# A change to a kernel

A Trainium2 kernel in raw Bass. Each change is traced through the code before it is run; then its result is given, and at the end why.

## The inputs

From the reference program:

~~~python
kernel_name = 'mk_gps_d2_gnn_r32_91c959'
~~~

The reference program's inputs, by name, type and shape:

~~~text
x: float32 [625, 256]
src: int32 [20625]
dst: int32 [20625]
edge_type_8: int32 [20625]
edge_weight1: float32 [20625, 1]
L0_gnn_basis: float32 [4, 256, 256]
L0_gnn_comp: float32 [8, 4]
L0_gnn_loop_weight: float32 [256, 256]
L0_gnn_bias_param: float32 [256]
L0_mix_Wq: float32 [256, 256]
L0_mix_bq: float32 [256]
L0_mix_Wk: float32 [256, 256]
L0_mix_bk: float32 [256]
L0_mix_Wv: float32 [256, 256]
L0_mix_bv: float32 [256]
L0_mix_Wo: float32 [256, 256]
L0_mix_bo: float32 [256]
L0_mix_W1: float32 [256, 1024]
L0_mix_b1: float32 [1024]
L0_mix_W2: float32 [1024, 256]
L0_mix_b2: float32 [256]
L0_mix_ln1_g: float32 [256]
L0_mix_ln1_b: float32 [256]
L0_mix_ln2_g: float32 [256]
L0_mix_ln2_b: float32 [256]
L0_ffn_Wr: float32 [256, 8]
L0_ffn_br: float32 [8]
L0_ffn_ln_g: float32 [8, 256]
L0_ffn_ln_b: float32 [8, 256]
L0_ffn_W1: float32 [8, 256, 1024]
L0_ffn_b1: float32 [8, 1024]
L0_ffn_W2: float32 [8, 1024, 256]
L0_ffn_b2: float32 [8, 256]
L1_gnn_W_bases: float32 [256, 128]
L1_gnn_W_comb: float32 [256, 96]
L1_gnn_b_comb: float32 [96]
L1_gnn_conv_bias: float32 [256]
L1_gnn_gn_weight: float32 [256]
L1_gnn_gn_bias: float32 [256]
L1_gnn_gn_mean_scale: float32 [256]
L1_mix_W_qk: float32 [2, 256, 256]
L1_mix_b_qk: float32 [2, 256]
L1_mix_W_v: float32 [256, 256]
L1_mix_b_v: float32 [256]
L1_mix_gamma: float32 [256]
L1_mix_beta: float32 [256]
L1_ffn_Wr: float32 [256, 64]
L1_ffn_br: float32 [64]
L1_ffn_W1: float32 [64, 256, 512]
L1_ffn_b1: float32 [64, 512]
L1_ffn_W2: float32 [64, 512, 256]
L1_ffn_b2: float32 [64, 256]
~~~

## The kernel

This version passes the check below. Parts that the changes do not touch are left out, as marked.

~~~python
from contextlib import ExitStack
import concourse.bass as bass
from concourse import mybir
F32 = mybir.dt.float32
BF16 = mybir.dt.bfloat16
I32 = mybir.dt.int32
U32 = mybir.dt.uint32
F16 = mybir.dt.float16
ALU = mybir.AluOpType
ACT = mybir.ActivationFunctionType
AX = mybir.AxisListType
N = 625
TP = 125
NT = N // TP
D = 256
KD = D // 128
NP = N + 1
# ... lines 18 to 25 left out
E1, H1 = 64, 512
DB = 128
NH, NK, FH = 8, 12, 32
CAP = 64
NBLK = E0 + (2 * N - E0) // 128
NFULL = 14
SPARE = E1 * CAP
GC = 3
EG = EC // GC
WIN = 16
OW = 5
NW = -(-N // WIN)
NPAD = NW * WIN
# ... lines 39 to 42 left out
TCOL = 256
PARTS = ((0, 2), (2, 4), (4, 5))
# ... lines 45 to 54 left out
EPS = 1e-5
# ... lines 56 to 62 left out
class Chain:
    def __init__(self, eng, sem):
        self.eng, self.sem, self.n, self.off = eng, sem, 0, None
    def mark(self, ins):
        self.n += 1
        ins.then_inc(self.sem, 1)
    def wait(self):
        self.eng.wait_ge(self.sem, self.n if self.off is None else self.off + self.n)
    def done(self, ins):
        self.mark(ins)
        self.wait()
# ... lines 74 to 78 left out
def gps_kernel(nc, a):
    with ExitStack() as ctx:
# ... lines 81 to 84 left out
        ps = ctx.enter_context(nc.psum_tensor("ps", [128, 8, 512], F32))
        iota_f = sb("iota_f", [128, 128])
        iota16 = sb("iota16", [128, NPAD], F16)
        ident = sb("ident", [128, 128])
        identb = sb("identb", [128, 128], BF16)
        headmask = sb("headmask", [128, 128])
        ones = sb("ones", [128, 128])
# ... lines 92 to 118 left out
        arena = sb("arena", [128, 6144 + 5 * NT * NPAD])
# ... lines 120 to 135 left out
        wr1 = sb("wr1", [128, KD, E1])
# ... lines 137 to 139 left out
        xn = sb("xn", [TP, NT, D])
        xnT = sb("xnT", [128, KD, NP])
        turned2 = sb("turned2", [128, 2 * KD * NP])
        xT2 = turned2[:, 0:KD * NP].rearrange("p (c n) -> p c n", c=KD)
        ya = sb("ya", [TP, NT, D])
        yb_all = sb("yb", [128, NT, D])
        yb = yb_all[0:TP]
        stats = sb("stats", [TP, NT, 6])
        mv = sb("mv", [TP, NT, 2])
        rstd = sb("rstd", [TP, NT])
# ... lines 150 to 164 left out
        picks = sb("picks", [TP, 3 * NT * E1 + 3 * NT * 8])
# ... lines 166 to 183 left out
        gmean = tmpf[:, 0:D]
# ... lines 185 to 191 left out
        nodeid = sb("nodeid", [TP, NT])
        slotf = sb("slotf", [TP, NT, 2])
        fits = sb("fits", [TP, NT, 2])
# ... lines 195 to 197 left out
        rowf = sb("rowf", [TP, NT, 2])
        over = sb("over", [TP, 1])
        overi = sb("overi", [TP, 1], I32)
# ... lines 201 to 271 left out
        spot_f, spot_blk, spot_low, who_p, who_t = (picks[:, k * 2 * NT:(k + 1) * 2 * NT] for k in range(5))
        step128 = picks[:, 10 * NT:10 * NT + E1 // 2]
# ... lines 274 to 278 left out
        ew = [[arena[:, at:at + 2048].rearrange("p (e n) -> p e n", e=2) for at in pair] for pair in EW_AT]
# ... lines 280 to 284 left out
        lst = tmpf[:, 2 * D:2 * D + 6 * KD].rearrange("p (c n) -> p c n", c=KD)
        lmv = tmpf[:, 2 * D + 6 * KD:2 * D + 8 * KD].rearrange("p (c n) -> p c n", c=KD)
        lrs = tmpf[:, 2 * D + 8 * KD:2 * D + 9 * KD]
        lval = flat[0:TP, 1920:1920 + NT * D].rearrange("p (t d) -> p t d", t=NT)
# ... lines 289 to 294 stand in the diff
        btab = nc.dram_tensor("btab", [N, DB], F32, kind="Internal")
        xn_rows = [nc.dram_tensor(f"xn_rows{i}", [2 * N, D], F32, kind="Internal") for i in range(2)]
        fys = nc.dram_tensor("fys", [2 * N + NBLK * 128, D], F32, kind="Internal")
        ys = nc.dram_tensor("ys", [2 * N + SPARE, D], F32, kind="Internal")
# ... lines 299 to 304 left out
        dchain, rest_zero, pchain = sem("dve_step"), sem("rest_zero"), sem("pool_step")
# ... lines 306 to 329 left out
        var_ready, rstd_ready = sem("var_ready"), sem("rstd_ready")
        norm_ready = sem("norm_ready")
        tr_mm, tr_copied = sem("tr_mm"), sem("tr_copied")
# ... lines 333 to 338 left out
        r_mm, r_out, r_pre, r_exp = sem("r_mm"), sem("r_out"), sem("r_pre"), sem("r_exp")
        c_mm, c_out = sem("c_mm"), sem("c_out")
        mx_mm, mx_out, mx_kept = sem("mx_mm"), sem("mx_out"), sem("mx_kept")
        l_mm, l_out, l_pre, l_exp = sem("l_mm"), sem("l_out"), sem("l_pre"), sem("l_exp")
# ... lines 343 to 368 left out
        def row(name, parts=TP):
            return rows[0:parts, ROWS.index(name), :]
# ... lines 371 to 404 left out
        def block_steps(eng, step, b0, b1, done=0):
# ... lines 406 to 414 left out
        def blocks_wanted(eng):
            eng.wait_ge(blk_ready, 1)
            return eng.value_load(nblocks[0:1, 0:1], min_val=0, max_val=NBLK)
        def either(eng, more, most, all_):
            with eng.If(more > NFULL):
                all_()
                eng.nop()
# ... lines 422 to 427 stand in the diff
        turns = {}
        bases_kept = len(PROJECT_AT)
        @block.sync
        def _(sp):
            sp.dma_start(x[:, :, :], node_major(a["x"])).then_inc(ld_x, 16)
            for w, name in enumerate(("src", "dst", "edge_type_8")):
# ... lines 434 to 497 left out
            sp.wait_ge(norm_ready, 4)
            for k in range(2):
                sp.dma_start(node_major(xn_rows[0].ap()[k * N:(k + 1) * N, :]), xn[:, :, :]).then_inc(xn_stored, 16)
# ... lines 501 to 526 left out
            def every():
# ... lines 528 to 530 left out
                sp.wait_ge(b_y, NBLK)
                for q in range(2):
                    sp.wait_ge(fy_stored[q], 16 * ((NBLK + 1 - q) // 2))
# ... lines 534 to 584 left out
            sp.wait_ge(c_out, 16)
# ... lines 586 to 616 left out
        def _(pool):
# ... lines 618 to 623 left out
            pool.tensor_copy(identb[:, :], ident[:, :]).then_inc(consts_ready, 1)
# ... lines 625 to 636 left out
            pool.memset(ones[:, :], 1.0).then_inc(consts_ready, 1)
# ... lines 638 to 647 left out
            def scatter_rows(results, src, col, sem_):
                pool.indirect_dma_start(results.ap(), bass.IndirectOffsetOnAxis(ap=goes[:, col:col + 1], axis=0), src,
                                        None, bounds_check=2 * N - 1, oob_is_err=False).then_inc(sem_, 16)
# ... lines 651 to 727 left out
        def _(pe):
            pe.wait_ge(consts_ready, 4)
            ntr = [0]
            def turn(src, ready, count, b0=0):
                pe.wait_ge(ready, count)
                for j in range(KD):
                    for t in range(NT):
                        bk, off = (b0 + j, t * TP) if t < 4 else (b0 + 2, j * TP)
                        m = pe.transpose(ps[:, bk, off:off + TP], src[:, t, j * 128:(j + 1) * 128],
                                         ident[0:TP, 0:TP])
                m.then_inc(tr_mm, 1)
                ntr[0] += 1
            def turned():
                pe.wait_ge(tr_copied, ntr[0])
            def keep_running(n, bank):
                for _ in range(n):
                    pe.matmul(ps[:, bank, :], zerob[:, 0:128], zerob[:, :], start=True, stop=True)
# ... lines 745 to 763 left out
            pe.matmul(ps[0:EP, 3, 0:EG], ones[0:1, 0:EP], glow, start=True, stop=True).then_inc(ed_mm, 1)
# ... lines 765 to 804 left out
            def turn_vectors():
# ... lines 806 to 811 left out
                m.then_inc(tr_mm, 1)
# ... lines 813 to 845 left out
            def mixed_turn(j):
                pe.wait_ge(m_out, 17)
                pe.wait_ge(norm_ready, 2)
# ... lines 849 to 853 left out
                m.then_inc(tr_mm, 1)
# ... lines 855 to 882 left out
            def aggregate(part, i):
                t0, t1 = PARTS[part]
# ... lines 885 to 911 left out
            def window_sums(s, u, first):
                for t in range(NT):
                    at = s * 1536 + t * TCOL
# ... lines 915 to 931 left out
            def wide_groups():
                pe.sem_inc(e_used, 1)
# ... lines 934 to 942 left out
                pe.sem_inc(flushed, EG - NW)
                for at, piece in order:
                    piece()
            spread = pe.value_load(wide[0:1, 0:1], min_val=0, max_val=E)
            counts = ntr[0], nm[0]
# ... lines 948 to 950 left out
            with pe.Else():
                ntr[0], nm[0] = counts
                narrow_groups()
                pe.nop()
# ... lines 955 to 966 stand in the diff
                for s in range(s0, s1):
                    for n0, n1 in ((0, 512), (512, N)):
                        m = pe.matmul(ps[0:TP, 3 + n0 // 512, 0:n1 - n0], ones[0:TP, 0:TP], adjT[:, s, n0:n1],
                                      start=(s == 0), stop=(s == NT - 1))
                if s1 == NT:
                    m.then_inc(p_mm, 1)
            def ranks():
                pe.wait_ge(p_out, 1)
                pe.matmul(ps[0:TP, 3, 8:8 + NT], tri[:, :], cnt[:, :], start=True, stop=False, skip_group_check=True)
                for s in range(NT - 1):
                    pe.matmul(ps[0:TP, 3, 8 + s + 1:8 + NT], ones[0:TP, 0:TP],
# ... lines 978 to 981 left out
            def slots(ne):
                pe.wait_ge(r_out, moe["r"])
# ... lines 984 to 989 left out
                m.then_inc(r_mm, 1)
# ... lines 991 to 1002 left out
            def bias_turn(ne):
                pe.wait_ge(r_out, moe["r"])
# ... lines 1005 to 1007 left out
                m.then_inc(r_mm, 1)
                moe["r"] += 1
            def bias_products(ne, b2):
                pe.wait_ge(r_out, moe["r"])
# ... lines 1012 to 1101 left out
            def every():
                most()
                run_blocks(NFULL, NBLK)
                pe.wait_ge(b_y_out, NBLK)
# ... lines 1106 to 1115 left out
            def cproduct(m):
                nc_[0] += 1
                m.then_inc(c_mm, 1)
            def project_tiles():
# ... lines 1120 to 1122 left out
                for t in range(NT):
                    pe.wait_ge(norm_ready, 5 + t)
# ... lines 1125 to 1127 left out
                    m.then_inc(tr_mm, 1)
                    ntr[0] += 1
                    pe.wait_ge(tr_copied, ntr[0])
                    if t >= 2:
                        pe.wait_ge(c_out, t - 1)
# ... lines 1133 to 1146 left out
            def neighbour_sums(t):
                pe.wait_ge(c_out, 6 if t < 2 else 6 + t - 1)
# ... lines 1149 to 1154 left out
            def attend_queries():
                pe.wait_ge(ld_lw, 48)
                pe.wait_ge(c_out, 11)
# ... lines 1158 to 1196 left out
            def messages(b):
# ... lines 1198 to 1208 left out
                else:
# ... lines 1210 to 1212 left out
                    for j in range(4):
                        m = pe.transpose(ps[:, 6 + b % 2, j * 128:(j + 1) * 128],
                                         fetched[i][:, 4 * h + j, :], ident[:, :])
                m.then_inc(msg_mm, 1)
            def turn_runs(b):
                pe.wait_ge(run_step, b + 1)
                if b >= 2:
                    pe.wait_ge(run_out, b - 1)
                for r in range(0, edges_in(b), 128):
# ... lines 1222 to 1227 stand in the diff
            with pe.If(slow > 0):
                project_tiles()
                pe.wait_ge(c_out, NT)
                turned_bases()
                for t in range(NT):
# ... lines 1233 to 1249 left out
                for t in range(NT):
                    with pe.Fori(0, TP // 5) as i:
                        for u in range(5):
                            pe.wait_ge(mx_out, i * 5 + max(t * TP + u, 1))
# ... lines 1254 to 1256 left out
                            pe.matmul(ps[:, b0 + 1, 0:N - 512], row_, maskb[:, t, 512:N], start=True,
                                      stop=True).then_inc(mx_mm, 1)
                pe.wait_ge(mx_kept, N // 5)
                for t in range(NT):
# ... lines 1261 to 1266 stand in the diff
                project_tiles()
                pe.wait_ge(split_ready, 1)
                for b in range(NMB):
                    messages(b)
                    if b >= 2:
# ... lines 1272 to 1285 left out
                    if b == 15:
                        attend_lambda()
                    if b == 20:
                        attend_result()
# ... lines 1290 to 1313 stand in the diff
            place(E1 // 2, 2)
            keep_running(18, 5)
            def turn_rows(s):
                pe.wait_ge(xe_loaded[s % 4], 16 * (s // 4 + 1))
                if s >= 2:
                    pe.wait_ge(s_xT_out, s - 1)
                for j in range(KD):
                    m = pe.transpose(ps[:, s % 2, j * 128:(j + 1) * 128],
                                     xe[s % 4].rearrange("r (p c) -> r c p", c=KD)[:, j, :], ident[:, :])
# ... lines 1323 to 1374 left out
        def _(act):
            def sqrt_of(dst, src, count):
                act.wait_ge(var_ready, count)
                nc.scalar.activation(dst, src, ACT.Sqrt).then_inc(rstd_ready, 1)
            act.sem_inc(moe_act, 2)
# ... lines 1380 to 1443 left out
            moe = dict(r=0)
            def gates():
                moe["r"] += 1
                act.wait_ge(r_pre, moe["r"])
# ... lines 1448 to 1479 left out
            def keep_turned(t):
                act.wait_ge(tr_mm, turns["tiles"] + t + 1)
                nc.scalar.copy(xnT[:, :, t * TP:(t + 1) * TP],
                               ps[:, 4 + t % 2, 0:KD * TP].rearrange("p (c n) -> p c n", c=KD)).then_inc(tr_copied, 1)
            def keep_bases(t):
                act.wait_ge(c_mm, t + 1)
                nc.scalar.copy(bas[:, t, 0:DB], ps[0:TP, t % 2, 0:DB]).then_inc(g_out, 1)
# ... lines 1487 to 1495 left out
            def key_exp():
                for j in range(KD):
                    act.wait_ge(l_pre, j + 1)
                    nc.scalar.activation(xT2[:, j, 0:N], xT2[:, j, 0:N], ACT.Exp, bias=kmax[:, j:j + 1],
                                         accum_out=ksum[:, j:j + 1]).then_inc(l_exp, 1)
# ... lines 1501 to 1511 left out
            with act.If(slow > 0):
                keep_tiles()
                key_exp()
                sqrt_of(lrs[:, :], lrs[:, :], 12)
            with act.Else():
                keep_tiles()
                for b in range(NMB):
                    keep_runs(b)
                    if b == 4:
# ... lines 1521 to 1530 stand in the diff
            def keep_hidden(s):
                act.wait_ge(s_h, s + 1)
                if s >= 2:
                    act.wait_ge(s_hT, s - 1)
                nc.scalar.copy(hrows[:, s % 2, :], ps[:, 2 + s % 2, :]).then_inc(s_h_out, 1)
            def keep_result(s):
# ... lines 1537 to 1539 left out
                nc.scalar.copy(ye[:, s % 3, :], ps[:, 6 + s % 2, 0:D]).then_inc(s_y_out, 1)
# ... lines 1541 to 1552 left out
        def _(dve):
# ... lines 1554 to 1558 left out
            def tt(out, p, q, op):
                return v.tensor_tensor(out, p, q, op)
# ... lines 1561 to 1564 left out
            step.wait()
            ntr = [0]
            def turn(dst, b0=0):
                ntr[0] += 1
                dve.wait_ge(tr_mm, ntr[0])
                for j in range(KD):
                    mark(v.tensor_copy(dst[:, j, 0:4 * TP], ps[:, b0 + j, 0:4 * TP]))
                v.tensor_copy(dst[:, :, 4 * TP:N], ps[:, b0 + 2, 0:KD * TP].rearrange("p (c n) -> p c n", c=KD)
                              ).then_inc(tr_copied, 1)
            nsq = [0]
            def root(out, var, eps):
                done(v.tensor_scalar(out, var, eps, None, ALU.add))
                v.reciprocal(out, out).then_inc(var_ready, 1)
                nsq[0] += 1
                dve.wait_ge(rstd_ready, nsq[0])
            nnorm = [0]
            def layernorm(dst, src, last=True):
                spreads_of(src)
                normalised(dst, src, last)
            def spreads_of(src):
                for t in range(NT):
                    mark(v.bn_stats(stats[:, t, :], src[:, t, :]))
                step.wait()
                for t in range(NT):
                    mark(v.bn_aggr(mv[:, t, :], stats[:, t, :]))
                step.wait()
            def normalised(dst, src, last=True):
# ... lines 1592 to 1597 left out
                if last:
                    m.then_inc(norm_ready, 1)
                    nnorm[0] += 1
                    dve.wait_ge(norm_ready, nnorm[0])
                else:
                    step.wait()
# ... lines 1604 to 1611 left out
            for h, n in enumerate(ROWCH):
# ... lines 1613 to 1616 left out
                step.wait()
# ... lines 1618 to 1631 left out
            tt(compblk[:, :, :], compk[:, :].unsqueeze(1).to_broadcast([CU * R0, CU, KC]),
               sameunit[:, :].unsqueeze(2).to_broadcast([CU * R0, CU, KC]), ALU.mult).then_inc(edges_ready, 1)
            dve.wait_ge(ed_mm, 1)
            tt(types[:, :, :], ps[0:EP, 1, 0:EC].unsqueeze(2).to_broadcast([EP, EC, R0]),
               iota_f[0:EP, 0:R0].unsqueeze(1).to_broadcast([EP, EC, R0]), ALU.is_equal).then_inc(edges_ready, 1)
# ... lines 1637 to 1650 left out
            v.tensor_reduce(wide[:, :], gover, AX.X, ALU.max).then_inc(ed_out, 1)
            dve.wait_ge(ed_mm, 2)
            tt(dstw[:, :].rearrange("p (g u) -> p g u", u=GC),
               dstf[:, :].rearrange("p (g u) -> p g u", u=GC),
               ps[0:EP, 3, 0:EG].unsqueeze(2).to_broadcast([EP, EG, GC]), ALU.subtract).then_inc(ed_out, 1)
            dve.wait_ge(ed_out, 2)
            def edge_lists():
# ... lines 1658 to 1669 left out
                v.tensor_reduce(unsorted[:, :], dcmp[:, :], AX.X, ALU.add).then_inc(wide_out, 1)
# ... lines 1671 to 1681 left out
            def keep_vectors():
                ntr[0] += 1
                dve.wait_ge(tr_mm, ntr[0])
                mark(v.tensor_copy(vecs[:, :], ps[:, 6, 0:NVEC]))
                v.tensor_copy(b1cols[:, :, :], ps[:, 7, 0:4 * E1].rearrange("p (c e) -> p c e", c=4)
                              ).then_inc(tr_copied, 1)
                step.wait()
                dve.wait_ge(tr_copied, ntr[0])
# ... lines 1690 to 1692 left out
            def queries(j):
# ... lines 1694 to 1700 left out
                step.wait()
# ... lines 1702 to 1716 left out
            def key_value_sums():
                dve.wait_ge(m_mm, 8)
                for j in range(KD):
                    mark(tt(kvbd[:, j, :], ps[:, 6 + j, 0:128], headmask[:, :], ALU.mult))
                    mark(v.tensor_copy(scr[:, j:j + 1], ps[:, 6 + j, 128:129]))
                    step.wait()
# ... lines 1723 to 1735 left out
            def attended(t):
                dve.wait_ge(m_mm, 13 + t)
                done(tt(ya[:, t, :], ps[0:TP, 6 + t % 2, 0:D], row("bo"), ALU.add))
                tt(ya[:, t, :], ya[:, t, :], xn[:, t, :], ALU.add).then_inc(m_out, 1)
# ... lines 1740 to 1746 left out
            def first_shift():
                shift("ln1_b").then_inc(norm_ready, 1)
                nnorm[0] += 1
                dve.wait_ge(norm_ready, nnorm[0])
            def mixed_turn(j):
                ntr[0] += 1
                dve.wait_ge(tr_mm, ntr[0])
                mark(v.tensor_copy(xT2[:, j, 0:4 * TP], ps[:, 6, 0:4 * TP]))
                v.tensor_copy(xT2[:, j, 4 * TP:N], ps[:, 7, 0:TP]).then_inc(tr_copied, 1)
            def mixed(t):
                dve.wait_ge(m_mm, 34 + t)
                tt(ya[:, t, :], ya[:, t, :], ps[0:TP, 6 + t % 2, 0:D], ALU.add).then_inc(m_out, 1)
# ... lines 1759 to 1762 left out
            def add_part(part):
                t0, t1 = PARTS[part]
# ... lines 1765 to 1795 left out
            def narrow_groups():
                for g in range(EG + 2):
# ... lines 1798 to 1806 left out
                    if g < EG:
                        if g % OW == 0:
                            n = min(OW, EG - g) * GC
                            at = g // OW % 2
# ... lines 1811 to 1816 left out
                    flushes.wait()
# ... lines 1818 to 1831 left out
            def wide_groups():
                dve.wait_ge(coef_out, 6)
                sums = psflat[0:TP, 0:NT * TCOL].rearrange("p (t n) -> p t n", t=NT)
                for w in range(NW):
                    wide_step.done(v.tensor_scalar(dstw[:, :], dstf[:, :], float(w * WIN), None, ALU.subtract))
                    with dve.Fori(0, EG) as i:
                        wide_step.enter(i, 1)
                        dve.wait_ge(e_used, i + (w * EG + 1))
                        at = bass.ds(i * GC, GC)
# ... lines 1841 to 1843 left out
                        spread_window(0, at).then_inc(e_oh, 1)
# ... lines 1845 to 1870 left out
            moe = dict(y=0, r=0, x=0, g=0)
            def router(ne, rb, kept):
                r0 = moe["r"]
                dve.wait_ge(r_mm, r0 + 1)
                step.done(tt(lg[:, :, 0:ne], ps[0:TP, 6, 0:NT * ne].rearrange("p (t e) -> p t e", t=NT),
                             rb[0:TP, :].unsqueeze(1).to_broadcast([TP, NT, ne]), ALU.add))
                for t in range(NT):
                    mark(v.max(m8[:, t, :], lg[:, t, 0:ne]))
                step.wait()
                for t in range(NT):
                    mark(v.max_index(i8[:, t, :], m8[:, t, :], lg[:, t, 0:ne]))
                step.wait()
                done(v.tensor_copy(i8f[:, :, 0:2], i8[:, :, 0:2]))
                mark(v.tensor_copy(gate[:, :, :].rearrange("p t (k o) -> p t k o", o=2)[:, :, :, 0], m8[:, :, 0:2]))
                for k in range(2):
                    mark(tt(kept[:, k], iota_f[0:TP, 0:ne].unsqueeze(1).to_broadcast([TP, NT, ne]),
                            i8f[:, :, k:k + 1].to_broadcast([TP, NT, ne]), ALU.is_equal))
                step.wait()
                tt(chosen[:, :, 0:ne], kept[:, 0], kept[:, 1], ALU.add).then_inc(r_out, 1)
# ... lines 1890 to 1902 stand in the diff
                                            op1=ALU.add))
                done(tt(spot_row, iota_f[0:TP, :].unsqueeze(1).to_broadcast([TP, 2 * NT, 128]),
                        spot_low.unsqueeze(2).to_broadcast([TP, 2 * NT, 128]), ALU.is_equal))
                for h, who in enumerate((who_p, who_t)):
                    m = tt(spot_of[:, :, h, 0:nb], cols, who.unsqueeze(2).to_broadcast([TP, 2 * NT, nb]), ALU.mult)
# ... lines 1908 to 1920 left out
                v.scalar_tensor_tensor(out=spots[:, 0:nb], in0=ps[:, 7, E1 // 2:E1 // 2 + nb], scalar=float(TP),
                                       in1=spot_part[:, 0:nb], op0=ALU.mult, op1=ALU.add).then_inc(spots_out, 1)
# ... lines 1923 to 1927 left out
                tt(goes[:, 0:nb], empty[:, 0:nb], spot_part[:, 0:nb], ALU.add).then_inc(spots_out, 1)
                dve.wait_ge(spots_out, 2 * count)
            def expert_gates(ne, kept):
                r0 = moe["r"]
                tt(gate[:, :, 0:1], gate[:, :, 2:3], gate[:, :, 0:1], ALU.subtract).then_inc(r_pre, 1)
# ... lines 1933 to 1935 left out
                dve.wait_ge(r_exp, moe["g"])
# ... lines 1937 to 1941 left out
                tt(comb[:, :, 0:ne], comb[:, :, 0:ne], lg2[:, :, 0:ne], ALU.add).then_inc(r_out, 1)
                dve.wait_ge(r_out, r0 + 1)
            def degrees():
# ... lines 1945 to 1949 left out
                v.reciprocal(dinv[:, :], deg[:, :]).then_inc(var_ready, 1)
                nsq[0] += 1
                step.wait()
                v.tensor_scalar(miss[:, :], cnt[:, :], 0.0, -BIG, ALU.is_equal, ALU.mult).then_inc(p_out, 1)
            def ranks():
# ... lines 1955 to 1957 left out
                step.wait()
# ... lines 1959 to 1962 left out
            def turned_gates(ne):
                r0 = moe["r"]
                dve.wait_ge(r_mm, r0 + 2)
                mark(v.tensor_copy(combT[0:ne, 0:4 * TP], ps[0:ne, 6, 0:4 * TP]))
                v.tensor_copy(combT[0:ne, 4 * TP:N], ps[0:ne, 7, 0:TP]).then_inc(r_out, 1)
# ... lines 1968 to 1976 left out
            def dense(ne):
# ... lines 1978 to 1989 left out
                dve.wait_ge(moe_acc, moe["y"])
# ... lines 1991 to 2000 left out
            done(v.tensor_tensor_scan(blkend[:, :], ones[0:TP, 0:E0], blocks[:, :], 0.0, ALU.mult, ALU.add))
            mark(tt(ended[:, :, :], iota_f[0:1, 0:NBLK].unsqueeze(2).to_broadcast([1, NBLK, E0]),
                    blkend[0:1, :].unsqueeze(1).to_broadcast([1, NBLK, E0]), ALU.is_ge))
            done(tt(blocks[:, :], blkend[:, :], blocks[:, :], ALU.subtract))
            mark(v.tensor_copy(nblocks[:, :], blkend[0:1, E0 - 1:E0]))
            mark(v.tensor_reduce(blkf[:, :], ended[:, :, :], AX.X, ALU.add))
            done(v.tensor_scalar(blocks[:, :], blocks[:, :], 128.0, None, ALU.mult))
            v.tensor_scalar(blkexp[:, :], blkf[:, :], float(E0 - 1), None, ALU.min).then_inc(blk_ready, 1)
            done(tt(lg[:, :, 0:E0], ps[0:TP, 6, 0:NT * E0].rearrange("p (t e) -> p t e", t=NT),
                    blocks[:, :].unsqueeze(1).to_broadcast([TP, NT, E0]), ALU.add))
# ... lines 2011 to 2020 stand in the diff
            ranks()
            more = blocks_wanted(dve)
            def expert_of(s, c):
                return dve.value_load(blkexp[0:1, bass.ds(no(s, c, 0), 1)], min_val=0, max_val=E0 - 1)
# ... lines 2025 to 2072 left out
            def add_result(t):
# ... lines 2074 to 2081 left out
                v.reciprocal(rstd[:, t:t + 1], rstd[:, t:t + 1]).then_inc(var_ready, 1)
                nsq[0] += 1
            def normalise_tile(t):
                dve.wait_ge(rstd_ready, first_root + t + 1)
                v.tensor_scalar(xn[:, t, :], x[:, t, :], mv[:, t, 0:1], rstd[:, t:t + 1], ALU.subtract, ALU.mult
                                ).then_inc(norm_ready, 1)
                nnorm[0] += 1
            def keep_weights(t):
                dve.wait_ge(c_mm, t + 1)
                tt(wgt[:, t, :], ps[0:TP, 2 + t % 2, 0:NH * NK], bcomb[0:TP, :], ALU.add).then_inc(c_out, 1)
            left = agg[:, :, 0:DB]
            def add_tiles():
# ... lines 2094 to 2100 left out
                dve.wait_ge(norm_ready, nnorm[0])
# ... lines 2102 to 2105 left out
                tt(split[:, :, 2, :], left, split[:, :, 1, :], ALU.subtract).then_inc(split_ready, 1)
# ... lines 2107 to 2111 left out
                m.then_inc(c_out, 1)
            def neighbour_sums(t):
# ... lines 2114 to 2116 left out
                v.tensor_copy(agg[:, t, DB:2 * DB], ps[0:TP, t % 2, 0:DB]).then_inc(c_out, 1)
            ya4 = ya[:, :, :].rearrange("p t (h f) -> p t h f", h=NH)
            def weigh(k0, k1):
                for k in range(k0, k1):
                    w = wgt[:, :, :].rearrange("p t (h k) -> p t h k", h=NH)[:, :, :, k:k + 1].to_broadcast(
                        [TP, NT, NH, FH])
                    g = agg[:, :, k * FH:(k + 1) * FH].unsqueeze(2).to_broadcast([TP, NT, NH, FH])
                    if k == 0:
                        done(tt(ya4, w, g, ALU.mult))
                        done(tt(ya[:, :, :], ya[:, :, :], row("cbias").unsqueeze(1).to_broadcast([TP, NT, D]),
                                ALU.add))
# ... lines 2128 to 2139 stand in the diff
                    if k:
                        m.then_inc(c_out, 1)
                    else:
                        done(m)
            def queries():
# ... lines 2145 to 2149 left out
            def keys():
                for j in range(KD):
# ... lines 2152 to 2157 left out
                    dve.wait_ge(l_exp, j + 1)
                    v.reciprocal(ksum[:, j:j + 1], ksum[:, j:j + 1]).then_inc(l_out, 1)
            def values():
                for t in range(NT):
                    dve.wait_ge(l_mm, 5 + t)
                    tt(lval[:, t, :], ps[0:TP, 2 + t % 2, 0:D], row("lbv"), ALU.add).then_inc(l_out, 1)
# ... lines 2164 to 2167 left out
            def make_lambda():
# ... lines 2169 to 2171 left out
                step.wait()
                for j in range(KD):
                    mark(v.bn_stats(lst[:, j, :], lam[:, j, :]))
                step.wait()
                for j in range(KD):
                    mark(v.bn_aggr(lmv[:, j, :], lst[:, j, :]))
                step.wait()
# ... lines 2179 to 2195 left out
            with dve.If(slow > 0):
# ... lines 2197 to 2202 left out
                dve.wait_ge(c_out, 11)
# ... lines 2204 to 2216 left out
                dve.sem_inc(mx_out, 1)
                for t in range(NT):
                    with dve.Fori(0, TP // 5) as i:
                        for u in range(5):
                            n = t * TP + u
                            dve.wait_ge(mx_mm, i * 5 + (n + 1))
                            dve.wait_ge(mx_out, i * 5 + (n + 1))
# ... lines 2224 to 2226 left out
                            v.tensor_tensor_reduce(out=scr[:, 0:N], in0=src, in1=basT[:, :], scale=1.0,
                                                   scalar=-3e38, op0=ALU.add, op1=ALU.max,
                                                   accum_out=max5[:, u:u + 1]).then_inc(mx_out, 1)
                        dve.wait_ge(mx_out, i * 5 + (t * TP + 6))
# ... lines 2231 to 2237 left out
                for t in range(NT):
                    dve.wait_ge(c_out, 11 + t)
                    weigh_largest(t)
                dve.nop()
            with dve.Else():
# ... lines 2243 to 2255 left out
                for b in range(NMB):
# ... lines 2257 to 2264 left out
                    if b == 5:
                        dve.wait_ge(c_out, 11)
# ... lines 2267 to 2277 left out
                    if b in range(23, 39, 2):
                        weigh((b - 23) // 2, (b - 23) // 2 + 1)
                for t in range(NT):
                    dve.wait_ge(ends_of[t][0], ends_of[t][1] + 16)
                    mark_free(v.scalar_tensor_tensor(out=agg[:, t, 2 * DB:3 * DB], in0=got[:, t, :],
# ... lines 2283 to 2327 stand in the diff
                done(tt(lg2[:, :, :], sel[:, k], gate[:, :, 2 + k:3 + k].to_broadcast([TP, NT, E1]), ALU.mult))
                done(tt(lg[:, :, :], (comb, lg)[k][:, :, :], lg2[:, :, :], ALU.subtract))
            def keep_rows(s):
                dve.wait_ge(s_xT, s + 1)
# ... lines 2332 to 2395 left out
~~~

## The check

Each version is built for the chip and then run in the instruction-level simulator with its race detector on. The run must end, and the outputs must be finite and agree with the reference within bounds. A version can fail by a data race, a semaphore race, a deadlock, NaN or inf, wrong values, a read of memory that it has not written, or a refusal by the build. The simulator fills memory that was never written with NaN and refuses most reads of bytes that still belong to an earlier tile.

## Change 1, to the kernel above

~~~diff
--- before.py
+++ after.py
@@ -289,6 +289,7 @@
         smx = flat[0:TP, 1920 + NT * D:1920 + 2 * NT * D].rearrange("p (t d) -> p t d", t=NT)
         prod = arena[0:TP, 17408:17408 + NT * D].rearrange("p (t h f) -> p t h f", t=NT, h=NH)
         largest = arena[0:TP, 17408:17408 + 4 * D].rearrange("p (k h f) -> p k h f", k=4, h=NH)
+        weighed = [arena[0:TP, at:at + 4 * D] for at in (17408, 18688)]
         rtab = nc.dram_tensor("rtab", [E, DB], F32, kind="Internal")
         src_list = nc.dram_tensor("src_list", [E], F16, kind="Internal")
         new_node = nc.dram_tensor("new_node", [E + 1], BF16, kind="Internal")
@@ -422,6 +423,7 @@
             with eng.Else():
                 most()
                 eng.nop()
+        HALVES = ((0, 3), (3, NT))
         def is_last(s):
             return isinstance(s, int) and s in (NFULL - 1, NBLK - 1)
         block = ctx.enter_context(nc.Block())
@@ -955,12 +957,14 @@
             for i in range(NB0 * NT):
                 aggregate(2, i)
             moe = dict(h=0, y=0, r=0)
-            def router(ne, w_r, logits_src):
-                for t in range(NT):
+            def route_tiles(ne, w_r, logits_src, t0, t1):
+                for t in range(t0, t1):
                     for k in range(KD):
                         m = pe.matmul(ps[0:TP, 6, t * ne:(t + 1) * ne], logits_src[:, k, t * TP:(t + 1) * TP],
                                       w_r[:, k, :], start=(k == 0), stop=(k == KD - 1))
-                m.then_inc(r_mm, 1)
+                return m
+            def router(ne, w_r, logits_src):
+                route_tiles(ne, w_r, logits_src, 0, NT).then_inc(r_mm, 1)
                 moe["r"] += 1
             def degrees(s0, s1):
                 pe.wait_ge(adj_ready, 5)
@@ -1222,6 +1226,17 @@
                     n = min(128, edges_in(b) - r)
                     m = pe.transpose(ps[0:n, 4 + b % 2, r:r + 128], runs[:, b % 2, r:r + n], ident[:, :])
                 m.then_inc(run_mm, 1)
+            def column_sums(t):
+                return pe.matmul(ps[:, 2, 0:D], ones[0:TP, :], ya[:, t, :], start=(t == 0), stop=(t == NT - 1))
+            def weighted_sum(t):
+                pe.wait_ge(mx_out, t + 1)
+                if t >= 2:
+                    pe.wait_ge(c_out, 12 + t - 2)
+                pe.matmul(ps[0:TP, 6 + t % 2, 0:D], ident[0:TP, 0:TP], ya[:, t, :], start=True, stop=False)
+                for k in range(4):
+                    m = pe.matmul(ps[0:TP, 6 + t % 2, 0:D], ident[0:TP, 0:TP],
+                                  weighed[t % 2][:, k * D:(k + 1) * D], start=False, stop=(k == 3))
+                m.then_inc(mx_mm, 1)
             pe.wait_ge(p_out, 2)
             slow = pe.value_load(loose[0:1, 0:1], min_val=0, max_val=E)
             products, turns_made = nc_[0], ntr[0]
@@ -1261,6 +1276,10 @@
                     bk, off = (0, t * 128) if t < 4 else (1, 0)
                     m = pe.transpose(ps[0:TP, bk, off:off + 128], aggmT[:, t * TP:(t + 1) * TP], ident[:, :])
                 m.then_inc(mx_turned, 1)
+                for t in range(NT):
+                    pe.wait_ge(c_out, 12 + t)
+                    m = column_sums(t)
+                cproduct(m)
                 pe.nop()
             with pe.Else():
                 nc_[0], ntr[0] = products, turns_made
@@ -1290,24 +1309,38 @@
                 for b in (NMB - 2, NMB - 1):
                     turn_runs(b)
                 keep_running(44, 1)
+                for t in range(NT + 1):
+                    if t < NT:
+                        weighted_sum(t)
+                    if t:
+                        pe.wait_ge(c_out, 12 + t - 1)
+                        m = column_sums(t - 1)
+                cproduct(m)
                 pe.nop()
             for t in range(NT):
-                pe.wait_ge(c_out, 12 + t)
-                m = pe.matmul(ps[:, 2, 0:D], ones[0:TP, :], ya[:, t, :], start=(t == 0), stop=(t == NT - 1))
-                if t < NT - 1:
-                    keep_running(6, 5)
-            cproduct(m)
-            for t in range(NT):
-                pe.wait_ge(c_out, 17 + t)
+                pe.wait_ge(l_exp, KD + 1 + t)
                 m = pe.matmul(ps[:, 3, 0:D], ones[0:TP, :], yb[:, t, :], start=(t == 0), stop=(t == NT - 1))
             cproduct(m)
             pe.wait_ge(c_out, 21)
-            keep_running(44, 5)
-            pe.wait_ge(c_out, 22)
-            turn(xn, norm_ready, 10)
-            keep_running(4, 5)
+            keep_running(36, 5)
+            for g, (t0, t1) in enumerate(HALVES):
+                pe.wait_ge(norm_ready, 10 + g)
+                for j in range(KD):
+                    for t in range(t0, t1):
+                        m = pe.transpose(ps[:, 3 * g + j, (t - t0) * TP:(t - t0 + 1) * TP],
+                                         xn[:, t, j * 128:(j + 1) * 128], ident[0:TP, 0:TP])
+                m.then_inc(tr_mm, 1)
+                if g == 0:
+                    keep_running(12, 5)
+            turns["halves"] = ntr[0]
+            ntr[0] += 1
             turned()
-            router(E1, wr1, xnT)
+            route_tiles(E1, wr1, xnT, 0, HALVES[0][1])
+            ntr[0] += 2
+            turned()
+            m = route_tiles(E1, wr1, xnT, *HALVES[1])
+            m.then_inc(r_mm, 1)
+            moe["r"] += 1
             keep_running(24, 5)
             slots(E1)
             keep_running(28, 5)
@@ -1521,10 +1554,21 @@
                         key_exp()
                     if b == 13:
                         sqrt_of(lrs[:, :], lrs[:, :], 12)
+                for t in range(NT):
+                    act.wait_ge(mx_mm, t + 1)
+                    nc.scalar.copy(ya[:, t, :], ps[0:TP, 6 + t % 2, 0:D]).then_inc(c_out, 1)
                 act.nop()
+            for t in range(NT):
+                act.wait_ge(c_out, 17 + t)
+                nc.scalar.activation(yb[:, t, :], ya[:, t, :], ACT.Square).then_inc(l_exp, 1)
             sqrt_of(gmean[:, :], gmean[:, :], 13)
-            sqrt_of(rstd[:, :], rstd[:, :], 14)
-            act.wait_ge(norm_ready, 10)
+            for g, (t0, t1) in enumerate(HALVES):
+                sqrt_of(rstd[:, t0:t1], rstd[:, t0:t1], 14 + g)
+                act.wait_ge(tr_mm, turns["halves"] + g + 1)
+                if g == 0:
+                    nc.scalar.copy(xnT[:, :, 0:t1 * TP], ps[:, 0:2, 0:t1 * TP]).then_inc(tr_copied, 1)
+                else:
+                    nc.scalar.copy(xnT[:, 1, t0 * TP:N], ps[:, 4, 0:(t1 - t0) * TP]).then_inc(tr_copied, 1)
             for k in range(2):
                 act.dma_start(node_major(xn_rows[1].ap()[k * N:(k + 1) * N, :]), xn[:, :, :]).then_inc(xn_stored, 16)
             gates()
@@ -1890,13 +1934,13 @@
                 dve.wait_ge(r_out, r0 + 1)
                 dve.wait_ge(r_mm, r0 + 2)
                 moe["r"] = r0 + 1
+            def block_ends(nb):
+                mark(v.tensor_scalar(step128[:, 0:nb], iota_f[0:TP, 0:nb], 128.0, 128.0, ALU.mult, ALU.add))
             def place(nb, count, held_by=None):
                 each = spot_f.unsqueeze(2).to_broadcast([TP, 2 * NT, nb])
                 cols = spot_col[:, :, 0:nb]
-                done(v.tensor_scalar(step128[:, 0:nb], iota_f[0:TP, 0:nb], 128.0, None, ALU.mult))
                 done(tt(cols, each, step128[:, 0:nb].unsqueeze(1).to_broadcast([TP, 2 * NT, nb]), ALU.is_ge))
                 done(v.tensor_reduce(spot_blk, cols, AX.X, ALU.add))
-                done(v.tensor_scalar(spot_blk, spot_blk, -1.0, None, ALU.add))
                 mark(tt(cols, iota_f[0:TP, 0:nb].unsqueeze(1).to_broadcast([TP, 2 * NT, nb]),
                         spot_blk.unsqueeze(2).to_broadcast([TP, 2 * NT, nb]), ALU.is_equal))
                 done(v.scalar_tensor_tensor(out=spot_low, in0=spot_blk, scalar=-128.0, in1=spot_f, op0=ALU.mult,
@@ -2011,10 +2055,10 @@
             for k in range(2):
                 done(tt(lg2[:, :, 0:E0], sel0[:, k], lg[:, :, 0:E0], ALU.mult))
                 done(v.tensor_reduce(rowf[:, :, k:k + 1], lg2[:, :, 0:E0], AX.X, ALU.add))
+            block_ends(NBLK)
             mark(v.tensor_copy(who_p, nodeid[:, 0:1].to_broadcast([TP, 2 * NT])))
             mark(v.tensor_copy(who_t, iota_f[0:TP, 0:2 * NT]))
-            step.wait()
-            mark(v.tensor_copy(spot_f.rearrange("p (k t) -> p k t", k=2), rowf[:, :, :].rearrange("p t k -> p k t")))
+            done(v.tensor_copy(spot_f.rearrange("p (k t) -> p k t", k=2), rowf[:, :, :].rearrange("p t k -> p k t")))
             place(NBLK, 1)
             expert_gates(E0, sel0)
             turned_gates(E0)
@@ -2128,12 +2172,14 @@
                     else:
                         done(tt(prod, w, g, ALU.mult))
                         done(tt(ya4, ya4, prod, ALU.add))
-            def weigh_largest(t):
+            def largest_factors(t):
                 w = wgt[:, t, :].rearrange("p (h k) -> p k h", h=NH)[:, 8:NK, :].unsqueeze(3).to_broadcast(
                     [TP, NK - 8, NH, FH])
                 g = agg[:, t, 2 * DB:3 * DB].rearrange("p (k f) -> p k f", f=FH).unsqueeze(2).to_broadcast(
                     [TP, NK - 8, NH, FH])
-                done(tt(largest, w, g, ALU.mult))
+                return w, g
+            def weigh_largest(t):
+                done(tt(largest, *largest_factors(t), ALU.mult))
                 done(tt(largest[:, 0:2], largest[:, 0:2], largest[:, 2:4], ALU.add))
                 for k in range(2):
                     m = tt(ya4[:, t], ya4[:, t], largest[:, k], ALU.add)
@@ -2283,45 +2329,83 @@
                                                      scalar=miss[:, t:t + 1], in1=bas[:, t, 0:DB], op0=ALU.add,
                                                      op1=ALU.max))
                     dve.wait_ge(mx_agg, t + 1)
-                    weigh_largest(t)
+                    if t >= 2:
+                        dve.wait_ge(mx_mm, t - 1)
+                    tt(weighed[t % 2].rearrange("p (k h f) -> p k h f", k=4, h=NH), *largest_factors(t), ALU.mult
+                       ).then_inc(mx_out, 1)
+                dve.sem_inc(dchain, 3 * NT)
+                step.n += 3 * NT
                 dve.nop()
             dve.wait_ge(c_mm, 11)
             done(v.scalar_tensor_tensor(out=gmean[:, :], in0=ps[:, 2, 0:D], scalar=1.0 / N,
                                         in1=row("gnms", 128), op0=ALU.mult, op1=ALU.mult))
-            everywhere = gmean[0:TP, :].unsqueeze(1).to_broadcast([TP, NT, D])
             dve.wait_ge(btab_stored, 16 * NT)
             for t in range(NT):
-                done(tt(ya[:, t, :], ya[:, t, :], gmean[0:TP, :], ALU.subtract))
-                tt(yb[:, t, :], ya[:, t, :], ya[:, t, :], ALU.mult).then_inc(c_out, 1)
+                tt(ya[:, t, :], ya[:, t, :], gmean[0:TP, :], ALU.subtract).then_inc(c_out, 1)
+            dve.wait_ge(c_out, 21)
             dve.wait_ge(c_mm, 12)
             done(v.tensor_scalar(gmean[:, :], ps[:, 3, 0:D], 1.0 / N, EPS, ALU.mult, ALU.add))
             v.reciprocal(gmean[:, :], gmean[:, :]).then_inc(var_ready, 1)
             nsq[0] += 1
             dve.wait_ge(rstd_ready, nsq[0])
             done(tt(gmean[:, :], gmean[:, :], row("gnw", 128), ALU.mult))
-            done(tt(ya[:, :, :], ya[:, :, :], everywhere, ALU.mult))
-            done(tt(ya[:, :, :], ya[:, :, :], row("gnb").unsqueeze(1).to_broadcast([TP, NT, D]), ALU.add))
-            v.scalar_tensor_tensor(out=x[:, :, :], in0=ya[:, :, :], scalar=0.0, in1=x[:, :, :], op0=ALU.max,
-                                   op1=ALU.add).then_inc(c_out, 1)
-            dve.wait_ge(c_out, 22)
-            layernorm(xn, x)
-            turn(xnT)
+            def group_scale(t0, t1):
+                done(tt(ya[:, t0:t1, :], ya[:, t0:t1, :], gmean[0:TP, :].unsqueeze(1).to_broadcast([TP, t1 - t0, D]),
+                        ALU.mult))
+            def group_add(t0, t1):
+                done(tt(ya[:, t0:t1, :], ya[:, t0:t1, :], row("gnb").unsqueeze(1).to_broadcast([TP, t1 - t0, D]),
+                        ALU.add))
+                done(v.scalar_tensor_tensor(out=x[:, t0:t1, :], in0=ya[:, t0:t1, :], scalar=0.0, in1=x[:, t0:t1, :],
+                                            op0=ALU.max, op1=ALU.add))
+            def group_spread(t0, t1):
+                for t in range(t0, t1):
+                    mark(v.bn_stats(stats[:, t, :], x[:, t, :]))
+                step.wait()
+                for t in range(t0, t1):
+                    mark(v.bn_aggr(mv[:, t, :], stats[:, t, :]))
+                step.wait()
+                done(v.tensor_scalar(rstd[:, t0:t1], mv[:, t0:t1, 1:2].rearrange("p t o -> p (t o)"), EPS, None,
+                                     ALU.add))
+                v.reciprocal(rstd[:, t0:t1], rstd[:, t0:t1]).then_inc(var_ready, 1)
+                nsq[0] += 1
+            def group_norm(t0, t1):
+                dve.wait_ge(rstd_ready, nsq[0])
+                for t in range(t0, t1):
+                    m = v.tensor_scalar(xn[:, t, :], x[:, t, :], mv[:, t, 0:1], rstd[:, t:t + 1],
+                                        ALU.subtract, ALU.mult)
+                    if t < t1 - 1:
+                        mark(m)
+                m.then_inc(norm_ready, 1)
+                nnorm[0] += 1
+            group_scale(*HALVES[0])
+            group_add(*HALVES[0])
+            group_spread(*HALVES[0])
+            group_scale(*HALVES[1])
+            group_norm(*HALVES[0])
+            group_add(*HALVES[1])
+            group_spread(*HALVES[1])
+            group_norm(*HALVES[1])
+            dve.wait_ge(tr_mm, turns["halves"] + 2)
+            v.tensor_copy(xnT[:, 0, HALVES[1][0] * TP:N], ps[:, 3, 0:(NT - HALVES[1][0]) * TP]).then_inc(tr_copied, 1)
             router(E1, rb1, sel)
             pos = ps[0:TP, 6, 0:NT * E1].rearrange("p (t e) -> p t e", t=NT)
             for k in range(2):
                 done(tt(lg2[:, :, :], sel[:, k], pos, ALU.mult))
                 done(v.tensor_reduce(slotf[:, :, k:k + 1], lg2[:, :, :], AX.X, ALU.add))
-            done(v.tensor_reduce(over[:, :], ps[0:TP, 6, NT * E1:(NT + 1) * E1], AX.X, ALU.max))
-            mark(v.tensor_scalar(overi[:, :], over[:, :], float(CAP), None, ALU.is_gt))
+            block_ends(E1 // 2)
             done(v.tensor_scalar(fits[:, :, :], slotf[:, :, :], float(CAP), None, ALU.is_lt))
             done(v.tensor_scalar(slotf[:, :, :], slotf[:, :, :], float(CAP - 1), None, ALU.min))
             done(v.scalar_tensor_tensor(out=rowf[:, :, :], in0=i8f[:, :, 0:2], scalar=float(CAP),
                                         in1=slotf[:, :, :], op0=ALU.mult, op1=ALU.add))
-            for k in range(2):
-                mark(v.tensor_copy(spot_f[:, k * NT:(k + 1) * NT], rowf[:, :, k]))
-                mark(tt(who_p[:, k * NT:(k + 1) * NT], nodeid[:, 0:1].to_broadcast([TP, NT]), fits[:, :, k], ALU.mult))
-                mark(tt(who_t[:, k * NT:(k + 1) * NT], iota_f[0:TP, k * NT:(k + 1) * NT], fits[:, :, k], ALU.mult))
+            held_rows_ = fits[:, :, :].rearrange("p t k -> p k t")
+            mark(v.tensor_copy(spot_f.rearrange("p (k t) -> p k t", k=2), rowf[:, :, :].rearrange("p t k -> p k t")))
+            mark(tt(who_p.rearrange("p (k t) -> p k t", k=2),
+                    nodeid[:, 0:1].unsqueeze(2).to_broadcast([TP, 2, NT]), held_rows_, ALU.mult))
+            done(tt(who_t.rearrange("p (k t) -> p k t", k=2),
+                    iota_f[0:TP, 0:2 * NT].rearrange("p (k t) -> p k t", k=2), held_rows_, ALU.mult))
             place(E1 // 2, 2, fits[:, :, :])
+            done(v.tensor_reduce(over[:, :], ps[0:TP, 6, NT * E1:(NT + 1) * E1], AX.X, ALU.max))
+            mark(v.tensor_scalar(overi[:, :], over[:, :], float(CAP), None, ALU.is_gt))
             expert_gates(E1, sel)
             done(tt(gate[:, :, 2:4], gate[:, :, 2:4], fits[:, :, :], ALU.mult))
             for k in range(2):
~~~

### Trace

1. Hunks in order.
 - `weighed`: arena columns 17408..18432 and 18688..19712.
 - `HALVES = ((0,3),(3,5))`.
 - PE `route_tiles` splits `router` (bank 6).
 - PE `column_sums` (bank 2) and `weighted_sum` (banks 6/7; `mx_out`, `c_out`, `mx_mm`).
 - Column sums move into both PE branches. The tail uses `l_exp`; transposes go into banks 0,1 and 3,4 (`norm_ready` 10/11, `tr_mm`, `tr_copied`).
 - ACT: copies into `ya`, Square into `yb`, two root halves, copies into `xnT`; the `norm_ready` 10 wait goes.
 - DVE: `block_ends` and the `place` arithmetic; no `step.wait()` before `spot_f`; `largest_factors`; `weighed` products; `sem_inc(dchain, 15)`; normalisation in halves; `who_p`/`who_t` as single operations; `over`/`overi` after `place`.

2. Space and operands of `weighed`. NW = 40, NPAD = 640, and the arena has 6144 + 5·5·640 = 22144 columns, so 19712 is inside. `prod` spans 17408..18688, so the second buffer starts at its end. The first overlaps `prod`, whose last user is `weigh(7, 8)` at b = 37; that ends in `done`, ahead of the products on the same DVE. Other tenants of 18688..19712 are in left-out layout lines; nothing printed collides. The 4·8·32 view has 1024 elements, the shape `largest` had. The arena, `ident` and `ya` are all F32, so the matmul operands agree.

3. The handshake in the fast branch.
 - t = 0: DVE writes `weighed[0]`, `mx_out` = 1. PE waits `mx_out` 1, runs five matmuls into bank 6, `mx_mm` = 1. ACT copies bank 6 into `ya[:, 0, :]`, `c_out` = 12.
 - t = 2: DVE waits `mx_mm` 1 before rewriting slot 0. PE waits `mx_out` 3 and `c_out` 12, the release of bank 6.
 - t = 4: DVE waits `mx_mm` 3, PE waits `c_out` 14, ACT raises `c_out` to 16.

 PE's reading of `ya[:, t, :]` is ordered before ACT's overwrite by `mx_mm`. `column_sums(t - 1)` waits `c_out` 12 + t − 1, exactly that copy. At t = 5 PE runs only the last column sum. No cycle: DVE needs only work on t − 2.

4. Can the open bank 2 group be spoiled by the interleaving? `first_mm` clears has_written bits over its own bank and quadrants only (the Trainium skill's PSUM page). The interleaved groups lie in banks 6 and 7, so bank 2 keeps its sums. Earlier use of 6 and 7 was `messages`. Before these groups PE passes `turn_runs(NMB - 1)`, which waits `run_step` NMB. The code that drains the messages is left out, so that last link is only consistent with the names.

5. `dchain`. `weigh_largest` has two `done` calls, then `done(m)` for k = 0 and `c_out` for k = 1: three per tile, 15 in all. The fast branch drops them and adds `sem_inc(dchain, 3 * NT)` with `step.n += 3 * NT`, so the later absolute value is unchanged in both branches. Could the immediate increment outrun a pending marked instruction and satisfy a wait early? The preceding products increment `mx_out`, and the aggregate before each is waited on through `mx_agg`. The `weigh` steps before the tail used `done`. No printed mark is pending there.

6. `c_out` after 11. Fast: ACT gives 12..16; slow: DVE's `weigh_largest` gives them. DVE's subtractions give 17..21 after `c_mm` 11, which PE raises only after waiting `c_out` 16. The increments of the two engines are therefore ordered. SP's `wait_ge(c_out, 16)` now implies `mx_mm` 5, so PE has finished reading `weighed` by then. The removed value 22 had one printed PE waiter and one DVE waiter, both removed.

7. Variance. DVE subtracts (`c_out` 17 + t) after `btab_stored`. ACT squares into `yb` and raises `l_exp` to KD + 1 + t = 3..7, after `key_exp`'s 2. PE waits those same values. DVE waits `c_out` 21 before overwriting `gmean`, so its own reads are done. `ya` is next rewritten after `c_mm` 12 and the root, both after all squares.

8. Normalised halves. `var_ready`: `gmean` 13, halves 14 and 15; ACT's counts are 14 + g. DVE scales half 1, then waits `rstd_ready` 14, normalises tiles 0..2 and raises `norm_ready` to 10. PE transposes into banks 0 and 1 (375 columns each), `tr_mm` = n + 1. ACT copies, `tr_copied` = n + 1, then takes root 15. DVE raises `norm_ready` to 11; PE fills banks 3 and 4 (250 columns); ACT copies bank 4 to chunk 1 and DVE bank 3 to chunk 0, at 375..625.
 Deadlock? ACT's wait for n + 1 needs only `norm_ready` 10, which needs only root 14. PE issues both groups before its first `turned()`, and half 1 can finish without that wait.

9. Could DVE's copy satisfy PE's first `tr_copied` wait in place of ACT's? DVE's copy follows `tr_mm` n + 2, hence `norm_ready` 11, hence root 15, which ACT issues after its first copy on a strict FIFO queue. So n + 1 always means the first copy. The second wait is n + 3, all three copies, whatever the order of the last two. `turns["halves"]` is set in the PE block, which stands before ACT and DVE. ACT's store of `xn` follows `tr_mm` n + 2, after PE read all of `xn`, so dropping the direct `norm_ready` wait loses no order.

10. Banks. Bank 3 held the squares' sums until DVE's `gmean` read; that precedes half 1. Bank 4 held run transposes that ACT drained earlier in its program. ACT reads 0,1 while PE writes 5, and later reads 4 while DVE reads 3. `route_tiles` writes bank 6 columns 0..192, then 192..320; a later `start` clears bits and not data, and every tile's K pair closes before the next.

11. `place`. The old count of spot ≥ 128·i, less 1, equals the new count of spot ≥ 128·(i + 1) for spots below 128·nb. E1: the largest row is 63·64 + 63 = 4095, under 32·128. `block_ends` is marked, and a following `done` waits for it in both uses. `who_p`, `who_t`, `spot_f` and `step128` are disjoint slices of `picks`. The rearranged `who` order k·NT + t matches the old slices, and `fits` is complete before them.

12. `over` now reads bank 6 columns 320..384 after `place`. Does PE overwrite bank 6 first? After its `place`, PE's printed work is `keep_running(18, 5)` and `turn_rows` in banks 0 and 1. Expert results use 6 + s % 2, but they need hidden rows built from `keep_rows`, which DVE issues after `over`'s `done`. The place products that are visible lie in bank 7. Readers of `overi` are left out; whether one relied on `spots_out` as proof cannot be seen.

13. Weighing. No printed line gives a failing schedule or a wrong count. The riskiest new access is the three-way `tr_copied` with ACT and DVE both filling `xnT`; `sqrt_of(rstd[:, t0:t1], ..., 14 + g)` after the first copy closes it. Remaining doubt lies in the arena tenants at 18688 and the late `overi`. The forecast is a pass.

Verdict before the run: it passes the check (chance of passing: 75 in 100).

### Result

The version passed the check. It also gave the right result on a Trainium2 chip.

## Why change 1 passed

A near version failed with a data race:

~~~text
RaceCondition: Single-core race (core 0)
READ(picks) without proper synchronization with prior op WRITE(picks) which is DVE instruction #601, but this READ is only synchronized with DVE instructions through #600.
Prior Instruction I-16841 : DVE TensorCopy wait:S[dve_step]>=191 out=[dt.float32@picks_set:[[1080, 125], [1, 10]]] in=[dt.float32@rowf_set:[[10, 125], [1, 2], [2, 5]]]  update:S[dve_step]++1
Current Instruction I-16842 : DVE TensorTensor out=[dt.float32@arena_set+18432:[[22144, 125], [32, 10], [1, 17]]] in=[dt.float32@picks_set:[[1080, 125], [1, 10], [0, 17]], dt.float32@picks_set+50:[[1080, 125], [0, 10], [1, 17]]] op=AluOpType.is_ge  update:S[dve_step]++1
~~~

From that version to this one:

~~~diff
--- before.py
+++ after.py
@@ -2059,6 +2059,5 @@
             mark(v.tensor_copy(who_p, nodeid[:, 0:1].to_broadcast([TP, 2 * NT])))
             mark(v.tensor_copy(who_t, iota_f[0:TP, 0:2 * NT]))
-            step.wait()
-            mark(v.tensor_copy(spot_f.rearrange("p (k t) -> p k t", k=2), rowf[:, :, :].rearrange("p t k -> p k t")))
+            done(v.tensor_copy(spot_f.rearrange("p (k t) -> p k t", k=2), rowf[:, :, :].rearrange("p t k -> p k t")))
             place(NBLK, 1)
             expert_gates(E0, sel0)
~~~

The pass could most easily have broken at the first `place(NBLK, 1)`. The change deletes `done(v.tensor_scalar(step128...` from the head of `place`; its wait had also covered the `spot_f` copy left only marked just before the call. The first instruction of `place` is now the `ALU.is_ge` compare, which reads `spot_f` and `step128` itself, so its own trailing wait comes too late.

The version that passed ends the set-up with `done(v.tensor_copy(spot_f...`. That wait covers the copy and the earlier marks of `block_ends`, `who_p` and `who_t`. The second use ends the same way, with `done(tt(who_t...`.

The near version kept `step.wait()` before the copy and only marked the copy. Its message names exactly that pair: I-16841 writes ten columns of `picks` from `rowf`; I-16842 reads them, and `picks` at +50 (`step128`), with `is_ge`, while ordered only through DVE #600 of #601.

The deciding rule is the Trainium skill's VectorE page: queue order and the DRAIN do not make a same-engine read-after-write safe without a semaphore. Dropping the wait before the copy costs nothing: `rowf` was finished by its own `done`, and the marked slices of `picks` are disjoint. The near version on a chip: not run.

The trace in hindsight. The forecast was right. Step 11 came nearest the decisive place, with "a following `done` waits for it in both uses", but it said that of `block_ends`; it never asked who completes `spot_f` before the first compare, the pair on which the near version failed. Step 13 ranked `tr_copied` riskiest instead; steps 8 and 9 close that by correct counts.

Steps 2, 4 and 12 rested partly on left-out lines: arena tenants, the draining of the messages, readers of `overi`. The pass settles these for the tested run. The message also shows the compare's output at arena 18432, ten rows 32 columns apart with 17 written in each, so to 18737; with all 32 columns, as in the second `place`, the rows reach 18752 and overlap `weighed[1]` by 64 columns; the two `place` calls lie before and after the weighing.

To carry over. When an instruction with a wait is moved out of the head of a helper, list every marked write before the call that its wait also covered, and check that another wait now stands before the helper's first read of each.
